# A change to a kernel

A Trainium2 kernel in raw Bass. Each change is traced through the code before it is run; then its result is given, and at the end why.

## The inputs

From the reference program:

~~~python
kernel_name = 'mk_perceiver_d1_seqx_r4_1cd5a0'
~~~

The reference program's inputs, by name, type and shape:

~~~text
x: float32 [4, 64, 256]
ctx_512: float32 [4, 1024, 128]
L0_xattn_Wq: float32 [256, 1024]
L0_xattn_Wk: float32 [128, 1024]
L0_xattn_Wv: float32 [128, 1024]
L0_xattn_Wo: float32 [1024, 256]
L0_xattn_bo: float32 [256]
L0_attn_k: float32 [2048, 256]
L0_attn_v: float32 [2048, 256]
L0_ffn_router_w: float32 [8, 256]
L0_ffn_w1: float32 [8, 256, 1024]
L0_ffn_b1: float32 [8, 1024]
L0_ffn_w2: float32 [8, 1024, 256]
L0_ffn_b2: float32 [8, 256]
~~~

## The kernel

This version passes the check below. Parts that the changes do not touch are left out, as marked.

~~~python
from contextlib import ExitStack
from math import log
import itertools
import concourse.bass as bass
from concourse import mybir
F32 = mybir.dt.float32
I32 = mybir.dt.int32
F16 = mybir.dt.float16
ALU = mybir.AluOpType
ACT = mybir.ActivationFunctionType
AX = mybir.AxisListType
P = 128
# ... lines 13 to 15 left out
WSCALE = 256.0
BELOW_ONE = 1.0 - 2.0 ** -24
VSCALE = 256.0
GSCALE = 2.0 ** 14
# ... lines 20 to 24 left out
def perceiver_kernel(nc, x, ctx_in, wq, wk, wv, wo, bo, bank_k, bank_v, router_w, w1, b1, w2, b2, out):
    B, SEQ, D = x.shape
    KEYS, CD = ctx_in.shape[1:]
# ... lines 28 to 31 left out
    E, _, HID = w1.shape
    CAP = int(SEQ * 2.0 / E) + 1
    TOK = B * SEQ
    NJ = TOK // P
    DC = D // P
    KC = KEYS // P
    MC = INNER // P
    NB = NBANK // P
    HC = HID // P
    TPB = H * SEQ // P
    TILES = B * TPB
    GT = 4
    GROUPS = TILES // GT
# ... lines 45 to 50 stand in the diff
        def sem(name):
            return stack.enter_context(nc.semaphore(name))
        x_sb = sb("x_sb", [P, NJ, D])
        xn = sb("xn", [P, NJ, D])
        x1 = sb("x1", [P, NJ, D])
        xT = sb("xT", [P, DC, TOK])
        bo_bc = sb("bo_bc", [P, D])
        region_a = sb("region_a", [P, 4096])
        wk_sb = sb("wk_sb", [P, INNER])
        region_w = sb("region_w", [P, MC * CD])
        ctx_in32 = sb("ctx_in32", [P, 2, KC, CD])
        wv_sb = sb("wv_sb", [P, INNER])
        wo_sb = sb("wo_sb", [P, MC, D])
        region_q = sb("region_q", [P, 4096])
        region_c = sb("region_c", [P, 4096])
        region_x = sb("region_x", [P, 2 * KEYS])
        region_p = sb("region_p", [P, 3 * KEYS])
        region_t = sb("region_t", [P, 8192])
        region_0 = sb("region_0", [P, 4096])
        region_1 = sb("region_1", [P, 4096])
        region_k = sb("region_k", [P, 4096])
        region_v = sb("region_v", [P, NB * D])
# ... lines 73 to 84 stand in the diff
        slot_no = sb("slot_no", [P, NJ, AS])
        count17 = sb("count17", [P, CAP], I32)
# ... lines 87 to 120 left out
        aT = region_w[:, :].rearrange("p (m t) -> p m t", m=MC)
        rb = [r.rearrange("p (m b s) -> p m b s", m=4, b=2)
# ... lines 123 to 137 stand in the diff
        actT = halves(region_t[:, 4096:8192]).rearrange("p w (j i t) -> p w j i t", j=NJ, i=NB)
        v_sb = region_k[:, :]
        v_split = halves(region_v[:, :])
# ... lines 141 to 163 stand in the diff
            return ps[:, r, n * BANK:n * BANK + width]
        def score_ps(g):
            return ps[:, 0, (g % 2) * KEYS:(g % 2 + 1) * KEYS]
        TURN0, TURN1, PV, MISC = range(4)
# ... lines 168 to 174 stand in the diff
        out_done = sem("out_done")
        pool_step = sem("pool_step")
# ... lines 177 to 181 left out
        turned = sem("turned")
# ... lines 183 to 187 left out
        small_ps, small_ok = sem("small_ps"), sem("small_ok")
        ctx_hi = sem("ctx_hi")
        ctx_lo = sem("ctx_lo")
# ... lines 191 to 205 left out
        scored = sem("scored")
# ... lines 207 to 217 left out
        vp_ps = sem("vp_ps")
        early_ps, early_out = sem("early_ps"), sem("early_out")
        vp_out = sem("vp_out")
        bank_ps = sem("bank_ps")
# ... lines 222 to 239 left out
        gather_ps = sem("gather_ps")
        gather_act = sem("gather_act")
# ... lines 242 to 258 stand in the diff
        SETUP = 2
        dma_tiles = {g for g in range(TILES - GT) if g % 3 or g == 0}
        pe_tiles = [g for g in range(TILES) if g not in dma_tiles]
        STEPS = TILES + 2
# ... lines 263 to 279 left out
        def first_unit(g):
            return SETUP + 2 * pe_tiles.index(g)
        EH = E // 2
# ... lines 283 to 291 left out
        def _(sp):
            def load_w1(e):
                n = e % RING
                if n == e:
                    if n == 0:
                        for key in staged_items[-STAGES:]:
                            sp.wait_ge(part_turned[slot(key)], turned_count(key))
# ... lines 299 to 307 stand in the diff
                    sp.wait_ge(w1_lo, DC * (n - 1))
# ... lines 309 to 315 stand in the diff
                load_w1(e)
                load_w2(e)
            sp.dma_start(x_sb[:, :, :], x.rearrange("(j b) s d -> (b s) j d", j=NJ)).then_inc(x_in, 16)
            wq_v = wq.rearrange("(c p) n -> p c n", p=P)
            sp.dma_start(wq_sb[:, :, 0:BANK], wq_v[:, :, 0:BANK]).then_inc(wq_in[0], 16)
            sp.dma_start(wk_sb[:, :], wk).then_inc(wk_in, 16)
# ... lines 322 to 328 stand in the diff
            sp.dma_start(v_sb.rearrange("p (i d) -> p i d", i=NB), bank_v.rearrange("(p i) d -> p i d", i=NB)).then_inc(v_in, 16)
            def context(b):
                sp.wait_ge(ctx_lo, b - 1)
                if b == 2:
                    sp.wait_ge(turned, 2)
                sp.dma_start(ctx_in32[:, b % 2], ctx_v[b]).then_inc(ctx_ld[b], 16)
            context(2)
            def turn_context(b):
                sp.wait_ge(ctx_lo, b + 1)
                if b >= 2:
                    sp.wait_ge(scored, TPB * (b - 1))
# ... lines 340 to 346 left out
            for g in range(TILES):
# ... lines 348 to 358 left out
                if g in k_load_at:
                    n = k_load_at[g]
                    sp.dma_start(k_sb[:, 4 * n:4 * n + 4], k_v[:, 4 * n:4 * n + 4]).then_inc(k_in[n], 16)
                if g == 13:
                    sp.dma_start(wv_sb[:, :], wv).then_inc(wv_in, 16)
                if g == 14:
# ... lines 365 to 380 stand in the diff
                sp.dma_start(out_v[j], fin[:, j]).then_inc(out_done, 16)
            sp.wait_ge(out_done, 16 * NJ)
        @block.gpsimd
        def _(pool):
            steps = 0
            def link(ins):
                nonlocal steps
                steps += 1
                ins.then_inc(pool_step, 1)
                pool.wait_ge(pool_step, steps)
# ... lines 391 to 396 left out
            pool.affine_select(out=ident[:, :], in_=ident[:, :], compare_op=ALU.not_equal, fill=1.0,
                               base=0, pattern=[[-1, P]], channel_multiplier=1).then_inc(consts, 1)
# ... lines 399 to 410 left out
            def rank_constants():
                link(pool.memset(same_batch[:, :], 0.0))
                link(pool.memset(tie_factor[:, :], 1.0))
                for n in range(P // SEQ):
                    rows = slice(n * SEQ, (n + 1) * SEQ)
                    link(pool.memset(same_batch[rows, rows], 1.0))
                    link(pool.tensor_copy(own_column[rows, :], ident[rows, rows]))
                    link(pool.affine_select(out=tie_factor[rows, :], in_=tie_factor[rows, :], compare_op=ALU.is_gt,
                                            fill=BELOW_ONE, base=1, pattern=[[1, SEQ]], channel_multiplier=-1))
                link(pool.iota(count17[:, :], pattern=[[1, CAP]], base=0, channel_multiplier=0))
                link(pool.memset(slot_no[:, :, :], -1.0))
                for j in range(NJ):
# ... lines 423 to 428 stand in the diff
                n = item_no[key]
                if n < POOL_HI:
                    pool.wait_ge(exped, key[1] + 1)
                    link(pool.tensor_copy(staged[:, slot(key), 0], src))
                else:
                    pool.wait_ge(part_hi, n - POOL_HI + 1)
                pool.tensor_tensor(staged[:, slot(key), 1], src, staged[:, slot(key), 0], ALU.subtract).then_inc(part_lo, 1)
            def value_op(n):
                piece, op = divmod(n, 3)
                cols = slice(4 * piece * D, 4 * (piece + 1) * D)
# ... lines 439 to 486 left out
            pool.tensor_tensor(lexp[:, 0, :], euler[:, 0:1].to_broadcast([P, E]), larg[:, :], ALU.pow).then_inc(lexp_pool, 1)
            pool.wait_ge(prob_ok, 1)
            for dst, row, done in ((spread_in[0], own_column, spread_pool), (own_bound[0], tie_factor, bound_pool)):
                for h in range(2):
                    es = slice(h * EH, (h + 1) * EH)
                    pool.tensor_tensor(dst[:, es], per_expert(prob[:, 0, es]), per_token(row[:, :]), ALU.mult).then_inc(done, 1)
            lo, hi = 1, 2
            pool.wait_ge(var_ok, 7)
            power()
            def tokens_lo(j):
# ... lines 497 to 512 stand in the diff
                if u >= 2:
                    pe.wait_ge(turn_dve, u - 1)
            def turn(u, blocks):
                free_unit(u)
                for dst, src, idn in blocks:
                    mm = pe.transpose(dst, src, idn)
                mm.then_inc(turned, 1)
# ... lines 520 to 618 left out
            def values(j, half):
# ... lines 620 to 623 left out
                if j == 0:
                    dst = bank(1, MISC)
# ... lines 626 to 629 left out
                else:
                    dst = bank(1, half)
# ... lines 632 to 649 left out
            def turn_x1(j):
                pe.wait_ge(normed, NJ + j + 1)
                dst = bank(1, MISC)
# ... lines 653 to 704 left out
            def gather(j):
                pe.wait_ge(own_ok, j + 1)
                pe.wait_ge(xn_lo, j + 1)
# ... lines 708 to 714 stand in the diff
                if e < 2:
# ... lines 716 to 723 left out
                if e >= 2:
                    pe.wait_ge(hid_in, 2 * (e - 1))
                for m in range(HC):
                    hid = bank(0, 2 * (e % 2) + m // 4)
                    for c in range(DC):
                        for ww, xw in PARTS:
                            mm = pe.matmul(hid[:, (m % 4) * AS + slots.start:(m % 4) * AS + slots.stop],
                                           w1_split[e % 3][:, ww, c, m * P:(m + 1) * P], xgT[:, xw, c, e, slots],
# ... lines 732 to 778 stand in the diff
                    scores(g)
# ... lines 780 to 790 stand in the diff
                    pe.wait_ge(small_ok, 1)
                    queries(4, bank(1, MISC))
# ... lines 793 to 849 left out
            expert_up(0, slice(0, SLOTS))
            expert_up(1, slice(0, SLOTS))
# ... lines 852 to 867 stand in the diff
            def copy_turned(u, dst):
                act.wait_ge(turned, u + 1)
                act.copy(dst, bank(1, u % 2)).then_inc(turn_act, 1)
            def context_hi(b):
                act.wait_ge(ctx_ld[b], 16)
                act.copy(ctx_sb[:, b, 0], ctx_in32[:, b % 2]).then_inc(ctx_hi, 1)
            def qk_hi_part(n):
                act.wait_ge(qk_ps, n + 1)
                act.mul(qt[:, 0, :, 2 * n:2 * n + 2, :], qk_banks[n].rearrange("p (b q s) -> p b q s", b=B, q=2),
                        HD ** -0.5 / WSCALE).then_inc(qk_hi, 1)
# ... lines 878 to 955 left out
            def load_table(function):
                at_ = next(loads)
# ... lines 958 to 978 left out
            def first_hi(e):
                act.wait_ge(w1_in[e % RING], 16 * (e // RING + 1))
# ... lines 981 to 984 left out
                elif e == 1:
                    act.wait_ge(vp_ps, 2)
                else:
                    act.wait_ge(scored, TILES)
                for c in range(DC):
                    if e < 2:
# ... lines 991 to 1001 stand in the diff
            for n in range(4):
# ... lines 1003 to 1010 stand in the diff
            bank_turned(1, (0,))
# ... lines 1012 to 1021 left out
            load_table(ACT.Gelu)
            gathered(1, [0])
            first_hi(2)
            for e in range(E):
                for half in range(2):
# ... lines 1027 to 1046 stand in the diff
            def link(ins):
                nonlocal steps
                steps += 1
                ins.then_inc(dve_step, 1)
                dve.wait_ge(dve_step, steps)
            def lo_part(dst, hi, src, scale=None):
                if scale:
                    return dve.scalar_tensor_tensor(out=dst, in0=src, scalar=scale, in1=hi, op0=ALU.mult,
                                                    op1=ALU.subtract)
                return dve.tensor_tensor(dst, src, hi, ALU.subtract)
# ... lines 1057 to 1082 left out
            def query_weights_lo(n):
                dve.wait_ge(wq_hi, n + 1)
                cols = slice(256 * n, 256 * (n + 1))
# ... lines 1086 to 1110 left out
            def scale_values(j, half):
                dve.wait_ge(vp_ps if j else early_ps, half + 1)
                dve.wait_ge(misc_act, 4 * j + 3 + half)
                dve.tensor_tensor(aT[:, 4 * half:4 * half + 4, :],
                                  (bank(1, half) if j else bank(1, MISC)).rearrange("p (m t) -> p m t", m=4),
                                  rb[half].rearrange("p m b s -> p m (b s)"), ALU.mult).then_inc(vp_out if j else early_out, 1)
            def x1_lo(j):
                dve.wait_ge(x1T_hi, j + 1)
                lo_part(xT_split[:, 1, :, j * P:(j + 1) * P], xT_split[:, 0, :, j * P:(j + 1) * P],
                        bank(1, MISC, D).rearrange("p (c t) -> p c t", c=DC)).then_inc(x1T_ok, 1)
            def first_lo(e, cs=range(DC)):
                for c in cs:
# ... lines 1123 to 1128 stand in the diff
                    dve.tensor_copy(xgT[:, 1, c, :, j * SLOTS:(j + 1) * SLOTS],
                                    bank(j, 2 * c + 1)[:, 0:E * SLOTS].rearrange("p (e s) -> p e s",
                                                                                 e=E)).then_inc(gather_dve, 1)
            def residual1(j):
                dve.wait_ge(wo_ps, j + 1)
                dve.wait_ge(resid, NJ)
                dve.tensor_tensor(x1[:, j, :], bank(1, MISC)[:, 0:D], x1[:, j, :], ALU.add).then_inc(x1_ok, 1)
# ... lines 1136 to 1168 left out
            def router_spread():
# ... lines 1170 to 1172 left out
                for h in range(2):
                    es = slice(h * EH, (h + 1) * EH)
                    dve.scalar_tensor_tensor(out=spread_in[1][:, es], in0=per_expert(lexp[:, 1, es]), scalar=lrec[:, 1:2],
                                             in1=per_token(own_column[:, :]), op0=ALU.mult, op1=ALU.mult).then_inc(spread_ok, 1)
                for h in range(2):
                    es = slice(h * EH, (h + 1) * EH)
# ... lines 1179 to 1182 left out
            def compare(j, h):
                nonlocal steps
                es = slice(h * EH, (h + 1) * EH)
# ... lines 1186 to 1188 left out
                dve.tensor_tensor(above[j][:, es], bank(j, 2 + h, EH * SEQ).rearrange("p (e t) -> p e t", e=EH),
                                  own_bound[j][:, es], ALU.is_gt).then_inc(dve_step, 1)
                steps += 1
                return steps
            def count(j, h, compared):
                nonlocal steps
                es = slice(h * EH, (h + 1) * EH)
                dve.wait_ge(dve_step, compared)
                dve.tensor_reduce(rank[:, j, es], above[j][:, es], AX.X, ALU.add).then_inc(dve_step, 1)
# ... lines 1198 to 1204 stand in the diff
                if g >= 10 and (g - 10) % GT == 0:
                    copy_attended((g - 10) // GT)
# ... lines 1207 to 1210 left out
                if g < TILES:
                    dve.wait_ge(scored, g + 1)
                    dve.tensor_reduce(nmax[:, g:g + 1], score_ps(g), AX.X, ALU.max, negate=True).then_inc(nmax_ok, 1)
                    dve.wait_ge(nmax_ok, g + 1)
                    dve.tensor_scalar(nbias[:, g:g + 1], nmax[:, g:g + 1], log(PSCALE), None, ALU.add).then_inc(maxed, 1)
# ... lines 1216 to 1222 stand in the diff
                    qk_lo_part(n + 1)
                if g in (1, 3):
                    query_copy((g + 3) // 2)
                if g in recip_at:
# ... lines 1227 to 1231 left out
                    dve.tensor_copy(rden_wide, rden[:, GT * k:GT * k + GT].rearrange("p (q a) -> p q a", a=1).to_broadcast([P, GT, HD])).then_inc(recip, 1)
                if g >= 2 and g - 2 not in dma_tiles:
# ... lines 1234 to 1236 left out
                    for half in range(2):
                        lo_turned(first_unit(q) + half, *(pT[:, q % TURNED, w, 4 * half:4 * half + 4, :] for w in (1, 0)))
                if g == 26:
                    ln2 = variance(x1, [0])
                if g == 27:
                    normalise(x1, [0], ln2)
# ... lines 1243 to 1248 stand in the diff
            scale_values(1, 0)
            scale_values(1, 1)
# ... lines 1251 to 1257 stand in the diff
            x2_turned(0)
            bank_turned(1, [0])
# ... lines 1260 to 1281 left out
            dve.scalar_tensor_tensor(out=prob16[:, :, :, 1], in0=prob[:, :, :], scalar=GSCALE, in1=prob16[:, :, :, 0],
                                     op0=ALU.mult, op1=ALU.subtract).then_inc(prob16_ok, 1)
            gathered(1)
            def add_b1(e):
                for half in range(2):
                    dve.wait_ge(hid_ps, 2 * e + half + 1)
                    if e >= 2:
                        dve.wait_ge(hid_ok, 2 * (e - 2) + half + 1)
                    at_ = e * HC + 4 * half
                    dve.scalar_tensor_tensor(
                        out=h_in[:, e % 2, 4 * half:4 * half + 4, :],
                        in0=bank(0, 2 * (e % 2) + half)[:, 0:4 * AS].rearrange("p (m s) -> p m s", m=4),
                        scalar=1.0 / WSCALE, op0=ALU.mult, op1=ALU.add,
# ... lines 1295 to 1317 stand in the diff
_INS = ['x', 'ctx_512', 'L0_xattn_Wq', 'L0_xattn_Wk', 'L0_xattn_Wv', 'L0_xattn_Wo', 'L0_xattn_bo', 'L0_attn_k',
        'L0_attn_v', 'L0_ffn_router_w', 'L0_ffn_w1', 'L0_ffn_b1', 'L0_ffn_w2', 'L0_ffn_b2']
# ... lines 1320 to 1338 left out
~~~

## The check

Each version is built for the chip and then run in the instruction-level simulator with its race detector on. The run must end, and the outputs must be finite and agree with the reference within bounds. A version can fail by a data race, a semaphore race, a deadlock, NaN or inf, wrong values, a read of memory that it has not written, or a refusal by the build. The simulator fills memory that was never written with NaN and refuses most reads of bytes that still belong to an earlier tile.

## Change 1, to the kernel above

~~~diff
--- before.py
+++ after.py
@@ -45,6 +45,11 @@
     SLOTS = 2 * CAP
     AS = NJ * SLOTS
     RING = 4
+    GE = 3
+    EGROUPS = [range(n, min(n + GE, E)) for n in range(0, E, GE)]
+    LAST = len(EGROUPS) - 1
+    ROWS = GE * SLOTS
+    SPLIT2 = 3
     with ExitStack() as stack:
         def sb(name, shape, dt=F32):
             return stack.enter_context(nc.sbuf_tensor(name, shape, dt))
@@ -73,12 +78,12 @@
         ident = sb("ident", [P, P])
         ident16 = sb("ident16", [P, P], F16)
         prob16 = sb("prob16", [P, NJ, E, 2], F16)
-        slot_raw = sb("slot_raw", [AS, E])
-        slot_prob = sb("slot_prob", [AS, E])
+        slot_pick = sb("slot_pick", [ROWS, GE, 2])
+        slot_prob = sb("slot_prob", [ROWS, NJ * len(EGROUPS)])
         rw_sb = sb("rw_sb", [E, D])
         rwT = sb("rwT", [P, DC, E])
-        b1_sb = sb("b1_sb", [E * HC, P])
-        b1T = sb("b1T", [P, E * HC])
+        b1_sb = sb("b1_sb", [E * HC + 2 * E, P])
+        b1T = sb("b1T", [P, E * HC + 2 * E])
         same_batch = sb("same_batch", [P, P])
         own_column = sb("own_column", [P, SEQ])
         tie_factor = sb("tie_factor", [P, SEQ])
@@ -123,15 +128,17 @@
               for r in (wk_sb[:, 0:BANK], xT[:, :, :].rearrange("p c t -> p (c t)"))]
         def halves(region, n=None):
             return region.bitcast(F16).rearrange("p (w n) -> p w n", w=2)
-        def result_ps(e):
-            return (bank(0, 0) if e == E - 1 else bank(1, 1))[0:AS, 0:D]
+        def outcome_ps(n, cols=SLOTS):
+            return bank(1, 1)[:, 0:2 * NJ * len(EGROUPS[n]) * cols].rearrange("p (d j e s) -> p d j e s", d=2, j=NJ, s=cols)
+        def rows_ps(n, j):
+            return (bank(0, 0) if n == LAST and j else bank(1, 0)[:, j * D:])[0:SLOTS * len(EGROUPS[n]), 0:D]
         qt = halves(region_q[:, :]).rearrange("p w (b h s) -> p w b h s", b=B, h=H)
         ctx_sb = region_c[:, :].bitcast(F16).rearrange("p (b w c d) -> p b w c d", b=B, w=2, c=KC)
         ctxT = region_x[:, :].bitcast(F16).rearrange("p (n w k) -> p n w k", n=2, w=2)
         w1_split = [halves(r).rearrange("p w (c h) -> p w c h", c=DC)
                     for r in (region_x[:, :], region_a[:, 2048:4096], region_v[:, 0:2048])]
         probs = region_p[:, :].rearrange("p (n k) -> p n k", n=3)
-        b2_bc = region_p[0:AS, 0:E * D].rearrange("p (e d) -> p e d", e=E)
+        b2T = b1T[:, E * HC:].rearrange("p (e d) -> p d e", d=2)
         pT = region_t[:, 0:TURNED * KEYS].bitcast(F16).rearrange("p (n w c q) -> p n w c q", n=TURNED, w=2, c=KC)
         staged = region_0[:, 0:STAGES * KEYS].bitcast(F16).rearrange("p (n w k) -> p n w k", n=STAGES, w=2)
         act_bank = [region_t[:, 2048 * (1 - j):2048 * (2 - j)] for j in range(NJ)]
@@ -141,23 +148,30 @@
         k_sb = region_1[:, :].rearrange("p (i d) -> p i d", i=NB)
         kT = region_1[:, :].bitcast(F16).rearrange("p (i w c n) -> p i w c n", i=4, w=2, c=DC)
         xT_split = halves(wk_sb[:, BANK:BANK + DC * TOK]).rearrange("p w (c t) -> p w c t", c=DC)
-        rings = [region_0, region_k, region_c, region_q]
+        rings = [region_0, region_k, region_q, region_c]
         w1_sb = [r[:, 0:2048].rearrange("p (c n) -> p c n", c=DC) for r in rings]
         w2_sb = [r[:, 2048:4096].rearrange("p (m d) -> p m d", m=HC) for r in rings]
+        w2_split = [halves(r).rearrange("p w (m d) -> p w m d", m=HC)
+                    for r in (ctx_in32[:, :, :, :].rearrange("p b c d -> p (b c d)"), region_p[:, 0:2048], region_a[:, 0:2048])]
         at = 0
         def carve(n):
             nonlocal at
             at += n
             return region_1[:, at - n:at]
-        own = carve(NJ * E * AS // 2).bitcast(F16).rearrange("p (j e s) -> p j e s", j=NJ, e=E)
+        own = carve(NJ * E * SLOTS // 2).bitcast(F16).rearrange("p (j e s) -> p j e s", j=NJ, e=E)
         xgT = halves(carve(DC * E * AS)).rearrange("p w (c e s) -> p w c e s", c=DC, e=E)
-        ownT = carve(TOK).bitcast(F16)[0:AS, :].rearrange("p (n t) -> p n t", n=2)
-        y_split = region_t[0:AS, 0:2 * D].bitcast(F16).rearrange("p (n w d) -> p n w d", n=2, w=2)
-        y_sb = region_t[0:AS, 2304:2304 + 2 * D].rearrange("p (n d) -> p n d", n=2)
-        ownT_last = region_t[0:AS, 2816:2816 + TOK]
+        ownT = carve(TOK).bitcast(F16)[0:ROWS, :].rearrange("p (n t) -> p n t", n=LAST)
+        ownT_last = carve(TOK)[0:SLOTS * len(EGROUPS[LAST]), :]
+        y_last = region_t[0:SLOTS * len(EGROUPS[LAST]), 2304:2304 + NJ * D].rearrange("p (j d) -> p j d", j=NJ)
+        y_split = region_t[0:ROWS, 2816:2816 + LAST * NJ * D].bitcast(F16).rearrange("p (n w j d) -> p n w j d", n=LAST, w=2, j=NJ)
+        y_cols = 2 * NJ * ROWS
+        yT = [region_t[:, 6656 + n * y_cols:6656 + n * y_cols + 2 * NJ * SLOTS * len(es)].rearrange(
+            "p (d j e s) -> p d j e s", d=2, j=NJ, s=SLOTS) for n, es in enumerate(EGROUPS)]
+        slot_all = region_t[0:ROWS, 7936:7936 + NJ * len(EGROUPS) * 2 * GE].rearrange("p (n e w) -> p n e w", e=GE, w=2)
         h_in = region_t[:, 1024:1024 + 2 * HC * AS].rearrange("p (n m s) -> p n m s", n=2, m=HC)
         h_act = region_t[:, 4096:4096 + 2 * HC * AS].rearrange("p (n m s) -> p n m s", n=2, m=HC)
-        fin = region_t[:, 6144:6144 + NJ * D].rearrange("p (j d) -> p j d", j=NJ)
+        h_split = halves(region_t[:, 5184:5184 + 2 * HC * AS]).rearrange("p w (n m s) -> p w n m s", n=2, m=HC)
+        fin = region_t[:, 0:NJ * D].rearrange("p (j d) -> p j d", j=NJ)
         xn_split = halves(region_t[:, 2 * D:2 * D + NJ * D]).rearrange("p w (j d) -> p w j d", j=NJ)
         ps = stack.enter_context(nc.psum_tensor("ps", [P, 2, 4 * BANK], F32))
         def bank(r, n, width=BANK):
@@ -168,7 +182,7 @@
         x_in, wk_in, wv_in, wo_in, bo_in = (sem(f"{n}_in") for n in ("x", "wk", "wv", "wo", "bo"))
         wq_in = [sem(f"wq_half{n}_in") for n in range(2)]
         ctx_ld = [sem(f"ctx{b}_in") for b in range(B)]
-        rw_in, b1_in, b2_in, v_in = (sem(f"{n}_in") for n in ("rw", "b1", "b2", "v"))
+        rw_in, b1_in, v_in = (sem(f"{n}_in") for n in ("rw", "b1", "v"))
         k_in = [sem(f"k_piece{n}_in") for n in range(4)]
         w1_in = [sem(f"w1_slot{n}_in") for n in range(RING)]
         w2_in = [sem(f"w2_slot{n}_in") for n in range(RING)]
@@ -242,17 +256,16 @@
         hid_ps = sem("hid_ps")
         hid_in = sem("hid_in")
         hid_ok = sem("hid_ok")
-        cleared = sem("cleared")
         prob16_ok = sem("prob16_ok")
         slot_ps, slot_read, slot_ok = sem("slot_ps"), sem("slot_read"), sem("slot_ok")
-        b2_scaled = sem("b2_scaled")
         ownT_ps = sem("ownT_ps")
         ownT_ok = sem("ownT_ok")
         y_hi, y_lo = sem("y_hi"), sem("y_lo")
         mixed_last = sem("mixed_last")
-        y_ps = sem("y_ps")
-        y_ok = sem("y_ok")
-        mixed = sem("mixed")
+        y_half, y_ps = sem("y_half"), sem("y_ps")
+        yT_ok, rows_turned = sem("yT_ok"), sem("rows_turned")
+        y_last_dve, y_last_act = sem("y_last_dve"), sem("y_last_act")
+        w2_hi, w2_lo, h_hi, h_lo = sem("w2_hi"), sem("w2_lo"), sem("h_hi"), sem("h_lo")
         fin_ok = sem("fin_ok")
         dve_step = sem("dve_step")
         act_step = sem("act_step")
@@ -299,9 +312,9 @@
                     if n == 1:
                         sp.wait_ge(v_lo, 4)
                     if n == 2:
+                        sp.wait_ge(scored, TILES)
+                    if n == 3:
                         sp.wait_ge(pv_ps, TILES)
-                    if n == 3:
-                        sp.wait_ge(scored, TILES)
                 elif n < 2:
                     sp.wait_ge(first_split, DC * (n + 1))
                 else:
@@ -309,7 +322,9 @@
                 sp.dma_start(w1_sb[n], w1[e].rearrange("(c p) n -> p c n", p=P)).then_inc(w1_in[n], 16)
             def load_w2(e):
                 n = e % RING
-                if e >= RING:
+                if RING <= e < RING + SPLIT2:
+                    sp.wait_ge(w2_lo, 2 * (e - RING + 1))
+                elif e >= RING:
                     sp.wait_ge(y_ps, e - RING + 1)
                 sp.dma_start(w2_sb[n], w2[e].rearrange("(m p) d -> p m d", p=P)).then_inc(w2_in[n], 16)
             def expert(e):
@@ -322,7 +337,8 @@
             ctx_v = ctx_in.rearrange("b (p c) d -> b p c d", c=KC)
             sp.dma_start(ctx_in32[:, 0], ctx_v[0]).then_inc(ctx_ld[0], 16)
             sp.dma_start(rw_sb[:, :], router_w).then_inc(rw_in, 16)
-            sp.dma_start(b1_sb[:, :], b1.rearrange("e (m p) -> (e m) p", p=P)).then_inc(b1_in, 16)
+            sp.dma_start(b1_sb[0:E * HC, :], b1.rearrange("e (m p) -> (e m) p", p=P)).then_inc(b1_in, 16)
+            sp.dma_start(b1_sb[E * HC:E * HC + 2 * E, :], b2.rearrange("e (m p) -> (e m) p", p=P)).then_inc(b1_in, 16)
             sp.dma_start(wq_sb[:, :, BANK:INNER], wq_v[:, :, BANK:INNER]).then_inc(wq_in[1], 16)
             sp.dma_start(bo_bc[:, :], bo.rearrange("(a d) -> a d", a=1).to_broadcast([P, D])).then_inc(bo_in, 16)
             sp.dma_start(ctx_in32[:, 1], ctx_v[1]).then_inc(ctx_ld[1], 16)
@@ -365,16 +381,16 @@
                     sp.dma_start(wo_sb[:, :, :], wo.rearrange("(m p) d -> p m d", p=P)).then_inc(wo_in, 16)
             expert(0)
             expert(1)
-            sp.wait_ge(turned, first_unit(TILES - 1) + 2)
-            sp.dma_start(b2_bc, b2.rearrange("(a e) d -> a e d", a=1).to_broadcast([AS, E, D])).then_inc(b2_in, 16)
+            expert(2)
             expert(3)
-            expert(2)
-            for e in range(RING, RING + 3):
-                load_w1(e)
-            load_w2(RING)
-            load_w1(RING + 3)
-            for e in range(RING + 1, E):
-                load_w2(e)
+            load_w1(4)
+            load_w2(4)
+            load_w1(5)
+            load_w2(5)
+            load_w2(6)
+            load_w1(6)
+            load_w1(7)
+            load_w2(7)
             out_v = out.rearrange("(j b) s d -> j (b s) d", j=NJ)
             for j in range(NJ):
                 sp.wait_ge(fin_ok, j + 1)
@@ -423,6 +439,12 @@
                     for n in range(2):
                         at_ = j * SLOTS + n * CAP
                         link(pool.tensor_copy(slot_no[64 * n:64 * n + 64, j, at_:at_ + CAP], count17[64 * n:64 * n + 64, :]))
+                link(pool.memset(slot_pick[:, :, :], 1.0 / GSCALE))
+                for w in range(2):
+                    link(pool.affine_select(out=slot_pick[:, :, w], in_=slot_pick[:, :, w], compare_op=ALU.is_gt, fill=0.0,
+                                            base=1, pattern=[[-SLOTS, GE]], channel_multiplier=1))
+                    link(pool.affine_select(out=slot_pick[:, :, w], in_=slot_pick[:, :, w], compare_op=ALU.is_gt, fill=0.0,
+                                            base=SLOTS, pattern=[[SLOTS, GE]], channel_multiplier=-1))
                 link(pool.tensor_copy(ident16[:, :], ident[:, :]))
                 pool.sem_inc(consts, 1)
             def staged_lo(key, src):
@@ -497,16 +519,15 @@
                 pool.wait_ge(xn_hi, j + 1)
                 pool.tensor_tensor(xn_split[:, 1, j, :], xn[:, j, :], xn_split[:, 0, j, :], ALU.subtract).then_inc(xn_lo, 1)
             tokens_lo(0)
-            pool.wait_ge(bank_ps, 4 * NJ)
-            for other in range(NJ):
-                pool.memset(own[:, 1 - other, :, other * SLOTS:(other + 1) * SLOTS], 0.0).then_inc(cleared, 1)
             tokens_lo(1)
-            for e in range(E - 1):
-                pool.wait_ge(y_hi, e + 1)
-                if e >= 2:
-                    pool.wait_ge(mixed, e - 1)
-                pool.tensor_tensor(y_split[:, e % 2, 1, :], y_sb[:, e % 2, :], y_split[:, e % 2, 0, :],
-                                   ALU.subtract).then_inc(y_lo, 1)
+            for e in range(SPLIT2):
+                for half in range(2):
+                    ms = slice(4 * half, 4 * half + 4)
+                    pool.wait_ge(hid_ok, 2 * e + half + 1)
+                    if e >= 2:
+                        pool.wait_ge(y_ps, e - 1)
+                    pool.tensor_tensor(h_split[:, 1, e % 2, ms, :], h_act[:, e % 2, ms, :], h_split[:, 0, e % 2, ms, :],
+                                       ALU.subtract).then_inc(h_lo, 1)
         @block.tensor
         def _(pe):
             def free_unit(u):
@@ -708,7 +729,7 @@
                 for c in range(DC):
                     for w in range(2):
                         mm = pe.matmul(bank(j, 2 * c + w)[:, 0:E * SLOTS], xn_split[:, w, j, c * P:(c + 1) * P],
-                                       own[:, j, :, j * SLOTS:(j + 1) * SLOTS],
+                                       own[:, j, :, :].rearrange("p e s -> p (e s)"),
                                        start=True, stop=True)
                         mm.then_inc(gather_ps, 1)
             def expert_up(e, slots):
@@ -732,47 +753,68 @@
                                            start=(c == 0 and ww + xw == 0), stop=(c == DC - 1 and ww == 1))
                     if m % 4 == 3 and slots.stop == AS:
                         mm.then_inc(hid_ps, 1)
+            def owned(n, j):
+                return own[:, j, EGROUPS[n].start:EGROUPS[n].stop, :].rearrange("p e s -> p (e s)")
             def slot_probs():
-                pe.wait_ge(cleared, NJ)
                 pe.wait_ge(prob16_ok, 1)
-                for e in range(E):
+                for n, es in enumerate(EGROUPS):
                     for j in range(NJ):
-                        at_ = 2 * (NJ * e + j)
-                        mm = pe.matmul(bank(0, 3)[0:AS, 480 + at_:480 + at_ + 2], own[:, j, e, :], prob16[:, j, e, :], start=True, stop=True)
+                        at_ = 480 + 2 * (NJ * es.start + j * len(es))
+                        mm = pe.matmul(bank(0, 3)[0:SLOTS * len(es), at_:at_ + 2 * len(es)], owned(n, j),
+                                       prob16[:, j, es.start:es.stop, :].rearrange("p e w -> p (e w)"), start=True, stop=True)
                 mm.then_inc(slot_ps, 1)
-            def turn_own(e):
-                if e:
-                    pe.wait_ge(ownT_ok, e)
+            def turn_own(n):
                 for j in range(NJ):
-                    mm = pe.matmul(bank(1, 0)[0:AS, j * P:(j + 1) * P], own[:, j, e, :], ident16[:, :], start=True, stop=True)
+                    dst = bank(1, 2) if n == LAST else bank(1, 0)[:, n * TOK:(n + 1) * TOK]
+                    mm = pe.matmul(dst[0:SLOTS * len(EGROUPS[n]), j * P:(j + 1) * P], owned(n, j), ident16[:, :],
+                                   start=True, stop=True)
                 mm.then_inc(ownT_ps, 1)
             def expert_down(e):
-                pe.wait_ge(w2_in[e % RING], 16 * (e // RING + 1))
-                pe.wait_ge(hid_ok, 2 * (e + 1))
-                if e == E - 1:
-                    pe.wait_ge(hid_in, 2 * (E - 1))
-                elif e:
-                    pe.wait_ge(y_ok, e)
-                for m in range(HC):
-                    mm = pe.matmul(result_ps(e), h_act[:, e % 2, m, :], w2_sb[e % RING][:, m, :],
-                                   start=(m == 0), stop=(m == HC - 1))
+                n, q = divmod(e, GE)
+                if e < SPLIT2:
+                    pe.wait_ge(w2_lo, 2 * (e + 1))
+                    pe.wait_ge(h_hi, 2 * (e + 1))
+                    parts = [(w2_split[e][:, ww], h_split[:, hw, e % 2]) for ww, hw in ((0, 0), (1, 0), (0, 1))]
+                else:
+                    pe.wait_ge(w2_in[e % RING], 16 * (e // RING + 1))
+                    pe.wait_ge(hid_ok, 2 * (e + 1))
+                    parts = [(w2_sb[e % RING], h_act[:, e % 2])]
+                if n and q == 0:
+                    pe.wait_ge(yT_ok, 2 * n)
+                for d in range(2):
+                    for k, (weight, hidden) in enumerate(parts):
+                        if k == 2:
+                            pe.wait_ge(h_lo, 2 * (e + 1))
+                        for m in range(HC):
+                            mm = pe.matmul(outcome_ps(n)[:, d, :, q, :], weight[:, m, d * P:(d + 1) * P],
+                                           hidden[:, m, :].rearrange("p (j s) -> p j s", j=NJ),
+                                           start=(m == 0 and k == 0), stop=(m == HC - 1 and k == len(parts) - 1))
+                    if e == E - 1 and d == 0:
+                        mm.then_inc(y_half, 1)
                 mm.then_inc(y_ps, 1)
-            def mix(e):
-                pe.wait_ge(ownT_ok, e + 1)
+            def turn_rows(n):
+                if n == 0:
+                    pe.wait_ge(ownT_ok, 1)
+                else:
+                    pe.wait_ge(y_lo, NJ * n)
+                for d in range(2):
+                    pe.wait_ge(yT_ok, 2 * n + d + 1)
+                    for j in range(NJ):
+                        mm = pe.transpose(rows_ps(n, j)[:, d * P:(d + 1) * P], yT[n][:, d, j].rearrange("p e s -> p (e s)"),
+                                          ident[:, :])
+                        if d:
+                            mm.then_inc(rows_turned, 1)
+            def mix(n):
+                pe.wait_ge(ownT_ok, 2)
                 for w in range(2):
-                    if w == 0:
-                        pe.wait_ge(y_hi, e + 1)
-                    else:
-                        pe.wait_ge(y_lo, e + 1)
                     for j in range(NJ):
-                        mm = pe.matmul(bank(1, 2 + j)[:, 0:D], ownT[:, e % 2, j * P:(j + 1) * P], y_split[:, e % 2, w, :],
-                                       start=(e == 0 and w == 0), stop=False)
-                mm.then_inc(mixed, 1)
+                        pe.wait_ge(y_lo if w else y_hi, NJ * n + j + 1)
+                        pe.matmul(bank(1, 2 + j)[:, 0:D], ownT[:, n, j * P:(j + 1) * P], y_split[:, n, w, j, :],
+                                  start=(n == 0 and w == 0), stop=False)
             def mix_last():
-                pe.wait_ge(ownT_ok, E)
-                pe.wait_ge(y_ok, E)
                 for j in range(NJ):
-                    pe.matmul(bank(1, 2 + j)[:, 0:D], ownT_last[:, j * P:(j + 1) * P], y_sb[:, (E - 1) % 2, :],
+                    pe.wait_ge(y_last_act if j else y_last_dve, 1)
+                    pe.matmul(bank(1, 2 + j)[:, 0:D], ownT_last[:, j * P:(j + 1) * P], y_last[:, j, :],
                               start=False, stop=True).then_inc(mixed_last, 1)
             for g in range(STEPS):
                 if g < TILES:
@@ -780,11 +822,11 @@
                 if g == 0:
                     pe.wait_ge(wkT_dve, 1)
                     pe.wait_ge(rw_ok, 1)
-                    pe.wait_ge(b1_in, 16)
+                    pe.wait_ge(b1_in, 32)
                     for c in range(DC):
                         pe.transpose(bank(1, MISC)[:, c * E:(c + 1) * E], rw_sb[:, c * P:(c + 1) * P], ident[0:E, 0:E])
-                    pe.transpose(bank(1, MISC)[:, 64:64 + E * HC], b1_sb[:, :],
-                                 ident[0:E * HC, 0:E * HC]).then_inc(small_ps, 1)
+                    pe.transpose(bank(1, MISC)[:, 64:64 + E * HC + 2 * E], b1_sb[:, :],
+                                 ident[0:E * HC + 2 * E, 0:E * HC + 2 * E]).then_inc(small_ps, 1)
                 if g == 1:
                     pe.wait_ge(q_act, 2)
                     query_keys(2, (bank(1, TURN0), bank(1, TURN1)))
@@ -852,16 +894,18 @@
             gather(1)
             slot_probs()
             expert_up(0, slice(SLOTS, AS))
-            turn_own(0)
-            pe.wait_ge(slot_read, 1)
+            for n in range(LAST + 1):
+                turn_own(n)
+            pe.wait_ge(slot_read, 2)
             for e in range(E):
                 if e + 1 < E:
                     expert_up(e + 1, slice(SLOTS if e == 0 else 0, AS))
-                if e + 1 < E:
-                    turn_own(e + 1)
+                if e and e % GE == 0:
+                    turn_rows(e // GE - 1)
                 expert_down(e)
-                if e:
-                    mix(e - 1)
+                if e and e % GE == 0:
+                    mix(e // GE - 1)
+            turn_rows(LAST)
             mix_last()
         @block.scalar
         def _(act):
@@ -991,11 +1035,23 @@
                         act.wait_ge(first_scaled, DC * e + c + 1)
                     act.mul(w1_split[e % 3][:, 0, c], w1_sb[e % RING][:, c], 1.0 if e < 2 else WSCALE).then_inc(w1_hi, 1)
             first_hi(0)
-            def result_hi(e):
-                act.wait_ge(y_ok, e + 1)
-                if e >= 2:
-                    act.wait_ge(mixed, e - 1)
-                act.copy(y_split[:, e % 2, 0, :], y_sb[:, e % 2, :]).then_inc(y_hi, 1)
+            def rows_hi(n):
+                act.wait_ge(slot_ok, 3)
+                act.wait_ge(rows_turned, NJ * (n + 1))
+                for j in range(NJ):
+                    act.mul(y_split[:, n, 0, j, :], rows_ps(n, j), slot_prob[:, NJ * n + j:NJ * n + j + 1]).then_inc(y_hi, 1)
+            def second_hi(e, pieces=range(2)):
+                act.wait_ge(w2_in[e], 16)
+                if e == 0:
+                    act.wait_ge(ctx_lo, B)
+                elif e == 1:
+                    act.wait_ge(turned, first_unit(TILES - 1) + 2)
+                else:
+                    act.wait_ge(vp_ps, 2)
+                for n in pieces:
+                    ms = slice(4 * n, 4 * n + 4)
+                    act.mul(w2_split[e][:, 0, ms, :], w2_sb[e][:, ms, :], WSCALE).then_inc(w2_hi, 1)
+            second_hi(0)
             bank_norm(0, range(4))
             load_table(ACT.Gelu)
             recip_copy(GROUPS - 1)
@@ -1003,8 +1059,11 @@
                 bank_gelu(0, n)
             bank_turned(0, (0, 1))
             bank_turned(0, (2, 3))
+            second_hi(1)
             first_hi(1)
+            second_hi(2, [0])
             x1_turned(1)
+            second_hi(2, [1])
             bank_norm(1, range(4))
             bank_gelu(1, 0)
             bank_gelu(1, 1)
@@ -1027,20 +1086,23 @@
                     act.wait_ge(hid_in, 2 * e + half + 1)
                     if e >= 2:
                         act.wait_ge(y_ps, e - 1)
+                    if e < SPLIT2:
+                        act.activation(h_split[:, 0, e % 2, 4 * half:4 * half + 4, :], h_in[:, e % 2, 4 * half:4 * half + 4, :],
+                                       ACT.Gelu).then_inc(h_hi, 1)
                     act.activation(h_act[:, e % 2, 4 * half:4 * half + 4, :], h_in[:, e % 2, 4 * half:4 * half + 4, :],
                                    ACT.Gelu).then_inc(hid_ok, 1)
                 if e == 0:
-                    act.wait_ge(b2_in, 16)
-                    act.wait_ge(slot_ok, 1)
-                act.mul(b2_bc[:, e, :], b2_bc[:, e, :], slot_prob[:, e:e + 1]).then_inc(b2_scaled, 1)
-                act.wait_ge(ownT_ps, e + 1)
-                if 2 <= e < E - 1:
-                    act.wait_ge(mixed, e - 1)
-                act.copy(ownT_last if e == E - 1 else ownT[:, e % 2, :], bank(1, 0)[0:AS, 0:TOK]).then_inc(ownT_ok, 1)
-                if e:
-                    result_hi(e - 1)
+                    act.wait_ge(ownT_ps, LAST)
+                    act.copy(ownT.rearrange("p n t -> p (n t)"), bank(1, 0)[0:ROWS, 0:LAST * TOK]).then_inc(ownT_ok, 1)
+                    act.wait_ge(ownT_ps, LAST + 1)
+                    act.copy(ownT_last, bank(1, 2)[0:SLOTS * len(EGROUPS[LAST]), 0:TOK]).then_inc(ownT_ok, 1)
+                if e and e % GE == 0:
+                    rows_hi(e // GE - 1)
                 if e + 3 < E:
                     first_hi(e + 3)
+            act.wait_ge(rows_turned, NJ * (LAST + 1))
+            act.mul(y_last[:, 1, :], rows_ps(LAST, 1),
+                    slot_prob[0:SLOTS * len(EGROUPS[LAST]), NJ * LAST + 1:NJ * LAST + 2]).then_inc(y_last_act, 1)
         @block.vector
         def _(dve):
             steps = 0
@@ -1123,6 +1185,11 @@
                     dve.wait_ge(w1_hi, DC * e + c + 1)
                     lo_part(w1_split[e % 3][:, 1, c], w1_split[e % 3][:, 0, c], w1_sb[e % RING][:, c],
                             WSCALE).then_inc(w1_lo, 1)
+            def second_lo(e, pieces=range(2)):
+                for n in pieces:
+                    dve.wait_ge(w2_hi, 2 * e + n + 1)
+                    ms = slice(4 * n, 4 * n + 4)
+                    lo_part(w2_split[e][:, 1, ms, :], w2_split[e][:, 0, ms, :], w2_sb[e][:, ms, :], WSCALE).then_inc(w2_lo, 1)
             def gathered(j):
                 for c in range(DC):
                     dve.wait_ge(gather_ps, 2 * (DC * j + c) + 2)
@@ -1198,7 +1265,7 @@
                 steps += 1
             def positions(j):
                 dve.wait_ge(dve_step, steps)
-                dve.tensor_tensor(own[:, j, :, j * SLOTS:(j + 1) * SLOTS], slot_no[:, j:j + 1, j * SLOTS:(j + 1) * SLOTS].to_broadcast([P, E, SLOTS]),
+                dve.tensor_tensor(own[:, j, :, :], slot_no[:, j:j + 1, j * SLOTS:(j + 1) * SLOTS].to_broadcast([P, E, SLOTS]),
                                   rank[:, j, :].rearrange("p (e a) -> p e a", a=1).to_broadcast([P, E, SLOTS]),
                                   ALU.is_equal).then_inc(own_ok, 1)
             for g in range(STEPS):
@@ -1216,7 +1283,11 @@
                 if g == 0:
                     dve.wait_ge(small_ps, 1)
                     dve.tensor_copy(rwT[:, :, :], bank(1, MISC, DC * E))
-                    dve.tensor_copy(b1T[:, :], bank(1, MISC)[:, 64:64 + E * HC]).then_inc(small_ok, 1)
+                    dve.tensor_copy(b1T[:, :], bank(1, MISC)[:, 64:64 + E * HC + 2 * E]).then_inc(dve_step, 1)
+                    steps += 1
+                    dve.wait_ge(dve_step, steps)
+                    scaled = b1T[:, E * HC:E * HC + 2 * SPLIT2]
+                    dve.tensor_scalar(scaled, scaled, WSCALE, None, ALU.mult).then_inc(small_ok, 1)
                 if g in (1, 3, 4):
                     n = 2 * ((g + 1) // 2) if g != 4 else 6
                     qk_lo_part(n)
@@ -1243,6 +1314,7 @@
                 if g == 29:
                     x1_lo(0)
             copy_attended(GROUPS - 2) if (STEPS - 1 - 10) // GT < GROUPS - 2 else None
+            second_lo(0)
             mean_square(0)
             copy_attended(GROUPS - 1)
             bank_turned(0, (0,))
@@ -1251,7 +1323,10 @@
             bank_turned(0, (1, 2, 3))
             residual1(1)
             normalise(x1, [1], variance(x1, [1]))
+            second_lo(1, [0])
             x1_lo(1)
+            second_lo(1, [1])
+            second_lo(2)
             mean_square(1)
             residual2(0)
             ln = variance(x2, [0])
@@ -1295,23 +1370,51 @@
                         in1=b1T[:, at_:at_ + 4].rearrange("p (m a) -> p m a", a=1).to_broadcast([P, 4, AS]),
                     ).then_inc(hid_in, 1)
             dve.wait_ge(slot_ps, 1)
-            dve.tensor_reduce(slot_raw[:, :], bank(0, 3)[0:AS, 480:480 + 4 * E].rearrange("p (e n) -> p e n", e=E), AX.X,
-                              ALU.add).then_inc(slot_read, 1)
-            dve.wait_ge(slot_read, 1)
-            dve.tensor_scalar(slot_prob[:, :], slot_raw[:, :], 1.0 / GSCALE, None, ALU.mult).then_inc(slot_ok, 1)
-            dve.wait_ge(slot_ok, 1)
+            def picked(rows, n):
+                return slot_pick[0:rows, 0:n, :].rearrange("p e w -> p (e w)").rearrange("p (a n) -> p a n", a=1)
+            slots = bank(0, 3)[:, 480:480 + 2 * NJ * E]
+            whole = NJ * LAST
+            last_rows, last_n = SLOTS * len(EGROUPS[LAST]), len(EGROUPS[LAST])
+            all_slots = slot_all[:, 0:whole].rearrange("p n e w -> p n (e w)")
+            last_slots = slot_all[0:last_rows, whole:whole + NJ, 0:last_n, :].rearrange("p n e w -> p n (e w)")
+            dve.tensor_tensor(all_slots, slots[0:ROWS, 0:whole * 2 * GE].rearrange("p (n k) -> p n k", n=whole),
+                              picked(ROWS, GE).to_broadcast([ROWS, whole, 2 * GE]), ALU.mult).then_inc(slot_read, 1)
+            dve.tensor_tensor(last_slots, slots[0:last_rows, whole * 2 * GE:].rearrange("p (n k) -> p n k", n=NJ),
+                              picked(last_rows, last_n).to_broadcast([last_rows, NJ, 2 * last_n]), ALU.mult).then_inc(slot_read, 1)
+            dve.wait_ge(slot_read, 2)
+            dve.tensor_reduce(slot_prob[:, 0:whole], all_slots, AX.X, ALU.add).then_inc(slot_ok, 1)
+            dve.tensor_reduce(slot_prob[0:last_rows, whole:whole + NJ], last_slots, AX.X, ALU.add).then_inc(slot_ok, 1)
+            dve.wait_ge(slot_ok, 2)
+            dve.tensor_scalar(slot_prob[:, 0:NJ], slot_prob[:, 0:NJ], 1.0 / WSCALE, None, ALU.mult).then_inc(slot_ok, 1)
+            dve.wait_ge(slot_ok, 3)
+            def collect(n, d):
+                es = EGROUPS[n]
+                bias = b2T[:, d, es.start:es.stop].rearrange("p (a e b) -> p a e b", a=1, b=1).to_broadcast([P, NJ, len(es), SLOTS])
+                dve.tensor_tensor(yT[n][:, d], outcome_ps(n)[:, d], bias, ALU.add).then_inc(yT_ok, 1)
+            def rows_lo(n):
+                dve.wait_ge(y_hi, NJ * (n + 1))
+                for j in range(NJ):
+                    dve.scalar_tensor_tensor(out=y_split[:, n, 1, j, :], in0=rows_ps(n, j), scalar=slot_prob[:, NJ * n + j:NJ * n + j + 1],
+                                             in1=y_split[:, n, 0, j, :], op0=ALU.mult, op1=ALU.subtract).then_inc(y_lo, 1)
             add_b1(0)
             for e in range(E):
                 if e + 1 < E:
                     add_b1(e + 1)
+                if e and e % GE == 0:
+                    rows_lo(e // GE - 1)
                 if e + 2 < E:
                     first_lo(e + 2)
-                dve.wait_ge(y_ps, e + 1)
-                dve.wait_ge(b2_scaled, e + 1)
-                if e >= 2:
-                    dve.wait_ge(y_lo, e - 1)
-                dve.scalar_tensor_tensor(out=y_sb[:, e % 2, :], in0=result_ps(e), scalar=slot_prob[:, e:e + 1],
-                                         in1=b2_bc[:, e, :], op0=ALU.mult, op1=ALU.add).then_inc(y_ok, 1)
+                if e % GE == GE - 1:
+                    dve.wait_ge(y_ps, e + 1)
+                    for d in range(2):
+                        collect(e // GE, d)
+            dve.wait_ge(y_half, 1)
+            collect(LAST, 0)
+            dve.wait_ge(y_ps, E)
+            collect(LAST, 1)
+            dve.wait_ge(rows_turned, NJ * LAST + 1)
+            dve.tensor_scalar(y_last[:, 0, :], rows_ps(LAST, 0), slot_prob[0:last_rows, NJ * LAST:NJ * LAST + 1], None,
+                              ALU.mult).then_inc(y_last_dve, 1)
             for j in range(NJ):
                 dve.wait_ge(mixed_last, j + 1)
                 dve.tensor_tensor(fin[:, j, :], bank(1, 2 + j)[:, 0:D], x2[:, j, :], ALU.add).then_inc(fin_ok, 1)
~~~

### Trace

1. Hunks in order.
 - Constants: GE=3, EGROUPS, LAST, ROWS, SPLIT2.
 - Tiles: `slot_pick`, `slot_prob`, wider `b1_sb`/`b1T`.
 - Views: `outcome_ps` (bank (1,1)), `rows_ps` (banks (1,0), (0,0)), `b2T`, rings 2/3 swapped, `w2_split` over `ctx_in32`, `region_p`, `region_a`; `own` halved; new `region_t` layout.
 - Semaphores: `b2_in`, `cleared`, `mixed`, `y_ok`, `b2_scaled` go; `y_half`, `yT_ok`, `rows_turned`, `w2_hi/lo`, `h_hi/lo` and `y_last_*` come.
 - SP: load order and waits; `b1_in` reaches 32.
 - Pool: `slot_pick`; `cleared` and the y low part leave; `h_lo`.
 - PE: `slot_probs`, `turn_own`, `expert_down`, `turn_rows`, `mix`.
 - ACT: `second_hi`, `rows_hi`, `h_split`, ownT copies.
 - DVE: `second_lo`, scaled bias, slot probabilities, `collect`, `rows_lo`, tail.

2. Numbers. The SP loads end at e=7, so E=8; P//SEQ and CAP give SEQ=64, CAP=17, SLOTS=34, AS=68, with NJ=2, D=256, HC=8. EGROUPS are 0-2, 3-5, 6-7; LAST=2, ROWS=102. `b1_sb` has 64+16=80 rows, within 128 partitions.

3. Do the `region_t` views collide? fin 0:512, xn_split 512:1024, h_in 1024:2112, y_last 2304:2816, y_split 2816:3840, h_act 4096:5184, h_split 5184:6272, yT 6656:7744, slot_all 7936:7972. All are disjoint. They overlie the old actT at 4096:8192, but h_in and h_act follow `hid_ps`, which PE raises after its bank work, and matmuls complete in program order.

4. Carve: own 272 words, xgT 1088, ownT 256, ownT_last 256, total 1872 of 4096. With `own` no longer padded, every element is written by `positions`, so the removed memset leaves no unwritten byte. The removed `bank_ps` wait also stood before `tokens_lo(1)`; that still waits `xn_hi` 2, which needs the second half's normalised x2 and so the finished bank work.

5. Bias: `b1_in` gets two DMAs of 16 and PE waits 32; only both full counts reach that. b1T columns 64:70 (experts 0-2, d=0,1) are scaled by 256 after a `dve_step` wait. The split experts' results carry 256 as well, and `slot_prob[:, 0:NJ]` is multiplied by 1/256, so the scale cancels.

6. Slot probabilities: outputs land at 480+6j, 492+6j and 504+4j, ending at 512. `slot_pick` keeps 34e <= p < 34(e+1), by 1+p-34e>0 and 34+34e-p>0. DVE reads bank (0,3), and PE waits `slot_read` 2 before `expert_up(1)` writes it again. That closes the bank.

7. SP and splitting. Ring 2 is now region_q (waits `scored`), ring 3 region_c (waits `pv_ps`); the waits moved with the regions. Overwriting w2 slots 0-2 waits `w2_lo` 2, 4, 6; slot 3 waits `y_ps` 4, after expert 3. `second_hi(0)` waits `ctx_lo` B, `second_hi(1)` waits the last transposed tile. `second_hi(2)` waits `vp_ps` 2 for region_a[0:2048], whose earlier user is left out. Can DVE and ACT block each other? ACT issues second_hi(1), first_hi(1), second_hi(2,[0]), x1_turned(1), second_hi(2,[1]). DVE normalises x1[1] before `second_lo(1,[0])`, and `second_lo(2)` follows `x1_lo(1)`. No printed cycle.

8. Hidden split: Pool waits `hid_ok` 2e+half+1 and writes the low part; PE waits `h_lo` 2(e+1). ACT's write for e+2 waits `y_ps` e+1, which lies behind that `h_lo`. Reuse is ordered.

9. Group handover. First trip: DVE at e=2 waits `y_ps` 3 and collects both d, making `yT_ok` 2; `expert_down(3)` waits `yT_ok` 2 before writing bank (1,1). Middle: `expert_down(6)` waits 4. During both, PE does not write (1,1) while DVE reads it. Each (q,d) accumulation group ends before the next start; the Trainium skill's PSUM page says `first_mm` clears bits, not data, so finished sums in that bank survive.

10. Rows: `turn_rows(0)` waits `ownT_ok` 1, since ACT read bank (1,0). ACT scales on `rows_turned` 2, DVE starts after `y_hi` 2, PE reuses the bank after `y_lo` 2. In the last group j=1 sits in bank (0,0), so DVE reading j=0 at `rows_turned` 5 and PE writing j=1 use different banks. mix waits `ownT_ok` 2, which frees bank (1,2).

11. Last trip, e=7. PE finishes d=0 and raises `mm.then_inc(y_half, 1)`, then goes straight on to d=1: eight fp32 matmuls into `outcome_ps(2)[:, 1, ...]`. DVE runs `dve.wait_ge(y_half, 1)` and `collect(LAST, 0)`, reading `outcome_ps(2)[:, 0]`. Are these different banks? `outcome_ps` is always `bank(1, 1)`; for n=2, d=0 is columns 0:136 and d=1 is 136:272, within one 512-column bank. The matmul writes all 128 partitions and the read covers all 128, so every quadrant is shared.

12. Does anything order them? PE has no wait between its d=0 and d=1 matmuls: parts has one entry for e=7, so the `k == 2` wait is never taken. The next PE wait, `yT_ok` 5 in `turn_rows(LAST)`, comes after every d=1 matmul. DVE's `wait_ge(y_ps, E)` comes after the read. The columns are disjoint, yet the Trainium skill says a TensorE write and a VectorE read in one bank and quadrant collide even at disjoint columns, and must be guarded by bank and quadrant.

13. Remaining tail: `mix_last` waits y_last_dve and y_last_act per j, and fin reads banks (1,2) and (1,3) after `mixed_last` j+1, while PE writes only the other bank. These close.

14. Weighing: layout, scales and handovers hold on the printed lines. The one unordered pair is DVE's `collect(LAST, 0)` against PE's d=1 matmuls in bank (1,1), invited by `y_half` on every schedule. The forecast is a PSUM bank conflict; the residual doubt is how the checker treats disjoint columns of one bank.

Verdict before the run: it fails with a data race (chance of passing: 21 in 100).

### Result

The version failed with a data race.

~~~text
PsumBankConflict: PSUM bank conflict (core 0): DVE READ(ps) and the earlier PE WRITE(ps) both use PSUM bank 5, partitions 0-31, and nothing orders them: the earlier instruction is PE instruction #2175 and engine DVE is only synchronized with PE instructions through #2167.
Prior Instruction I-2884 :  PE Matmult out=[dt.float32@ps_set+2730:[[4096, 128], [68, 2], [1, 34]]] in=[dt.float32@region_t_set+5116:[[8192, 128], [1, 68]], dt.float32@region_c_set+3968:[[4096, 128], [1, 128]]] start_tensor_calc=False stop_tensor_calc=True tile_size=(128, 128) tile_position=(0, 0)  update:S[y_ps]++1
Current Instruction I-3920 : DVE TensorTensor wait:S[y_half]>=1 out=[dt.float32@region_t_set+7472:[[8192, 128], [1, 136]]] in=[dt.float32@ps_set+2560:[[4096, 128], [1, 136]], dt.float32@b1T_set+76:[[80, 128], [0, 2], [2, 2], [0, 34]]] op=AluOpType.add  update:S[yT_ok]++1
~~~

## Trying a fix

Steps 11 and 12 found it: DVE's read at `ps_set+2560` is `collect(LAST, 0)`, PE's write at +2730 is expert 7's d=1 product, both bank 5. `y_half` reaches only PE #2167; the write is #2175. The first collect must wait `y_ps` E; `y_half` then has no use.

~~~diff
--- before.py
+++ after.py
@@ -263,5 +263,5 @@
         y_hi, y_lo = sem("y_hi"), sem("y_lo")
         mixed_last = sem("mixed_last")
-        y_half, y_ps = sem("y_half"), sem("y_ps")
+        y_ps = sem("y_ps")
         yT_ok, rows_turned = sem("yT_ok"), sem("rows_turned")
         y_last_dve, y_last_act = sem("y_last_dve"), sem("y_last_act")
@@ -790,6 +790,4 @@
                                            hidden[:, m, :].rearrange("p (j s) -> p j s", j=NJ),
                                            start=(m == 0 and k == 0), stop=(m == HC - 1 and k == len(parts) - 1))
-                    if e == E - 1 and d == 0:
-                        mm.then_inc(y_half, 1)
                 mm.then_inc(y_ps, 1)
             def turn_rows(n):
@@ -1409,7 +1407,6 @@
                     for d in range(2):
                         collect(e // GE, d)
-            dve.wait_ge(y_half, 1)
+            dve.wait_ge(y_ps, E)
             collect(LAST, 0)
-            dve.wait_ge(y_ps, E)
             collect(LAST, 1)
             dve.wait_ge(rows_turned, NJ * LAST + 1)
~~~

`y_ps` reaches 8 on the last d=1 matmul, so both collects read bank 5 after every PE write there. No cycle arises: that matmul waits nothing from these collects, and `turn_rows(LAST)` still gets `yT_ok` 5 and 6 in order. Its outputs use banks (1,0) and (0,0). The risk is a second fault in the tail or a wrong value that the stopped run had not reached; the printed waits and scales there agree, so it stays small. Chance of passing: 88 in 100.

The patched version passed the check.

The run confirms that waiting for `y_ps` 8 removes the conflict and that no second failure follows in the check; the patched version was not run on a chip. The patch cures the fault. It gives up the overlap that `y_half` was meant to buy: `collect(LAST, 0)` no longer runs beside the d=1 matmuls. The cause's "must wait `y_ps` E" is too strong: d=1 of the last group could go to another free bank, with `y_half` kept.

## Why change 1 failed

The rule that decides is in the message and in the Trainium skill's PSUM page: two engines on one bank and quadrant must be ordered, whatever the addresses. That page measured a TensorE write against a VectorE read as a collision with an error status and wrong data, so a run on a chip could go wrong too (this kernel: not run on one). Before the change, DVE waited `y_ps` e+1, raised by the last matmul into `result_ps(e)`, before it read.

The trace in hindsight. The forecast before the first run was right. Steps 11 and 12 decided it: the same bank for both d, and no PE wait between them. Step 12 misnames the next PE wait: `turn_rows(LAST)` waits `y_lo` 4 before `yT_ok` 5. Both come after every d=1 matmul, so the conclusion stands. The failing result settles the doubt in step 14 about disjoint columns: the checker objects by bank. Step 7 leaned on left-out lines for the earlier user of region_a, and step 3 for the bank work under `region_t`; neither was decisive, and the patched version passed with both unchanged. Step 3 is also wrong that the views overlie `actT` at 4096:8192: by its own numbers only `h_act`, `h_split`, `yT` and `slot_all` do, while `fin`, `xn_split`, `h_in`, `y_last` and `y_split` lie below 4096. The forecast did not rest on this.

To carry over. When a semaphore is added to let VectorE read the first half of a PSUM result while TensorE still computes the second, check that the two halves lie in different banks (or quadrants), because disjoint columns do not separate them.
